# A change to a kernel

A Trainium2 kernel in Tile for eight cores. Each change is traced through the code before it is run; then its result is given, and at the end why.

## The inputs

From the reference program:

~~~python
kernel_name = 'mk_decoder_postln_d1_seqx_r8_ddc8bf'
~~~

The reference program's inputs, by name, type and shape, before any split over the cores:

~~~text
x: bfloat16 [4, 512, 128]
ctx_1024: bfloat16 [4, 77, 128]
L0_attn_W_qkv: bfloat16 [384, 128]
L0_attn_W_o: bfloat16 [128, 128]
L0_xattn_Wq: bfloat16 [128, 128]
L0_xattn_bq: bfloat16 [128]
L0_xattn_Wk: bfloat16 [128, 128]
L0_xattn_bk: bfloat16 [128]
L0_xattn_Wv: bfloat16 [128, 128]
L0_xattn_bv: bfloat16 [128]
L0_xattn_Wo: bfloat16 [128, 128]
L0_xattn_bo: bfloat16 [128]
L0_ffn_Wg: bfloat16 [128, 8]
L0_ffn_W1: bfloat16 [8, 128, 512]
L0_ffn_b1: bfloat16 [8, 512]
L0_ffn_W2: bfloat16 [8, 512, 128]
L0_ffn_b2: bfloat16 [8, 128]
~~~

## The kernel

This version passes the check below. Lines that stand in the diff are not repeated here, as marked.

~~~python
import contextlib
import numpy as np
import concourse.bass as bass
from concourse import mybir
BF = mybir.dt.bfloat16
F32 = mybir.dt.float32
I32 = mybir.dt.int32
ACTF = mybir.ActivationFunctionType
# ... lines 9 to 14 stand in the diff
EPS = 1e-5
BLKS = ((0, 3), (1, 2))
GROUP = [list(range(8))]
def input_shard_spec():
    return {
        "x": (("core_a", "core_b"), None, None),
        "ctx_1024": (("core_a", "core_b"), None, None),
    }
def _tables():
    import ml_dtypes
    slopes = np.array([(2.0 ** -0.5) ** (i + 1) for i in range(H)])
    pos = np.arange(128)
    tab = np.zeros((128, 3 * 128 + 4 * 32))
    tab[:, 0:128] = np.eye(128)
    tab[:, 128:256] = np.eye(128) - 1.0 / 128
    tab[:, 256:384] = pos[:, None] <= pos[None, :]
    for kb in range(4):
        blk = np.ones((128, H, 2))
        blk[:, :, 0] = np.exp(-slopes[None, :] * (kb * 128 + pos)[:, None])
        tab[:, 384 + kb * 32:416 + kb * 32] = blk.reshape(128, 32)
    tabf = np.zeros((128, 128 + 8))
    tabf[:, 0:128] = np.eye(128)
    for j in range(4):
        tabf[:, 128 + j] = ((pos % 32) // 8 == j) * HD ** -0.5
    for row in range(16):
        r, j = row // 2, row % 2
        tabf[row, 132] = 4 * (r // 2) + BLKS[r % 2][j]
    return np.ascontiguousarray(tab).astype(ml_dtypes.bfloat16), tabf.astype(np.float32)
def kernel(tc, ins, outs):
    nc = tc.nc
    out = outs[0]
    tab_np, tabf_np = _tables()
    tab_d = nc.inline_tensor(tab_np, name="tab")
    tabf_d = nc.inline_tensor(tabf_np, name="tabf")
    with contextlib.ExitStack() as es:
        cst = es.enter_context(tc.tile_pool(name="cst", bufs=1))
        wk = es.enter_context(tc.tile_pool(name="wk", bufs=2))
# ... lines 52 to 84 stand in the diff
        bvb = cst.tile([SK, D], BF, name="bvb")
        nc.sync.dma_start(out=bvb[:], in_=ins["L0_xattn_bv"][:].unsqueeze(0).to_broadcast([SK, D]))
# ... lines 87 to 92 stand in the diff
        nc.sync.dma_start(out=wg[:], in_=ins["L0_ffn_Wg"][:, :])
        for q in range(2):
            nc.sync.dma_start(
# ... lines 96 to 102 stand in the diff
        t_i = cst.tile([128, 1], I32, name="t_i")
        nc.vector.tensor_scalar(out=t_i[:], in0=pid_i[:], scalar1=1, scalar2=None, op0=ALU.bitwise_and)
# ... lines 105 to 115 stand in the diff
        nc.gpsimd.memset(ones[:], 1.0)
        onesd = cst.tile([128, 128], BF, name="onesd")
        nc.gpsimd.memset(onesd[:], 1.0 / 128)
        nonesd = cst.tile([128, 128], BF, name="nonesd")
        nc.gpsimd.memset(nonesd[:], -1.0 / 128)
        mhalf = cst.tile([128, 2], F32, name="mhalf")
# ... lines 122 to 142 stand in the diff
        for i, (ct_, add) in enumerate(((-1.0, 0.0), (-3.0, 3.0))):
            a = cst.tile([16, 1], F32, name=f"ordA{i}")
            nc.gpsimd.tensor_scalar(out=a[:], in0=tc_[0:16, :], scalar1=ct_, scalar2=add, op0=ALU.mult, op1=ALU.add)
            b = cst.tile([16, 1], F32, name=f"ordB{i}")
# ... lines 147 to 251 stand in the diff
            nc.vector.tensor_tensor(
# ... lines 253 to 270 stand in the diff
            nc.vector.tensor_scalar(
                out=junk[:], in0=sl, scalar1=1e-13, scalar2=0.0, op0=ALU.is_ge, op1=ALU.add, accum_out=good[:, i, n:n + 1]
            )
            nc.vector.tensor_scalar(
# ... lines 275 to 404 stand in the diff
        ez = cst.tile([128, 2, 8], F32, name="ez")
        nc.vector.scalar_tensor_tensor(out=ez[:], in0=th[:], scalar=1.0, in1=thn[:], op0=ALU.add, op1=ALU.mult)
        z = cst.tile([128, 2, 1], F32, name="z")
        nc.vector.reduce_sum(out=z[:], in_=ez[:], axis=AX.X)
        s2 = cst.tile([128, 2, 1], F32, name="s2")
        nc.vector.tensor_tensor(out=s2[:], in0=ez[:, :, 0:1], in1=ez[:, :, 1:2], op=ALU.add)
        den = cst.tile([128, 2, 1], F32, name="den")
        nc.vector.scalar_tensor_tensor(out=den[:], in0=z[:], scalar=1e-9, in1=s2[:], op0=ALU.mult, op1=ALU.add)
        nc.vector.reciprocal(out=den[:], in_=den[:])
        wts = cst.tile([128, 2, 2], F32, name="wts")
        nc.vector.tensor_tensor(out=wts[:], in0=ez[:, :, 0:2], in1=den[:].to_broadcast([128, 2, 2]), op=ALU.mult)
        wo = cst.tile([128, 2, 2, 8], F32, name="wo")
        nc.vector.tensor_tensor(
# ... lines 418 to 424 stand in the diff
            mm(cp[:, i, 0:16], pre[:, i, :], call[:, 0:16], start=False)
        mm(cp[:, 2, 0:17], ones[0:16, :], call[:], start=False)
        tot1 = cst.tile([128, 1, E], F32, name="tot1")
        nc.vector.tensor_scalar(out=tot1[:], in0=cp[:, 2:3, 0:8], scalar1=CAP, scalar2=None, op0=ALU.min)
        p2 = cst.tile([128, 2, 2, 8], F32, name="p2")
        nc.vector.tensor_copy(out=p2[:, :, 0, :], in_=cp[:, 0:2, 0:8])
        nc.vector.tensor_tensor(
            out=p2[:, :, 1, :], in0=cp[:, 0:2, 8:16], in1=tot1[:].to_broadcast([128, 2, 8]), op=ALU.add
        )
        kw = cst.tile([128, 2, 2, 8], F32, name="kw")
        nc.vector.scalar_tensor_tensor(out=kw[:], in0=p2[:], scalar=CAP, in1=wo[:], op0=ALU.is_le, op1=ALU.mult)
# ... lines 436 to 496 stand in the diff
~~~

## The check

Each version is built for the chip and then run in the instruction-level simulator with its race detector on. The run must end, and the outputs must be finite and agree with the reference within bounds. A version can fail by a data race, a semaphore race, a deadlock, NaN or inf, wrong values, a read of memory that it has not written, or a refusal by the build. The simulator fills memory that was never written with NaN and refuses most reads of bytes that still belong to an earlier tile. Tile gives a tile its slot at its first write; tiles of one tag take their slots in the order in which the code first writes them, while other ready work may be reordered; a deadlock over slots is found when the kernel is built. The race detector takes semaphore waits and drains, with what follows from them, as order. Queue order serves between TensorE's matmuls and transposes, except in the row-tile case below; on another engine it does not order a compute instruction's write after an earlier compute instruction's read, whatever the distance. It also counts as data races, when nothing orders them, two engines on one PSUM bank and 32-partition quadrant, reads included; two matmuls from different row tiles of one tiling mode into one bank and quadrant; and two Pool instructions in which different Q7 cores both read or both write the same 16 partitions, the cores being counted from each operand's start partition. A wait on an engine's compute instruction covers its earlier compute instructions. Most reads of SBUF or PSUM bytes last written under another tensor's name are refused, padding included.

## Change 1, to the kernel above

~~~diff
--- before.py
+++ after.py
@@ -9,6 +9,7 @@
 ALU = mybir.AluOpType
 AX = mybir.AxisListType
 PSUM = bass.MemoryType.PSUM
+ET = mybir.EngineType
 H, HD, D, E, HID = 16, 8, 128, 8, 512
 SK = 77
 CAP = 256.0
@@ -52,33 +53,34 @@
         pp = es.enter_context(tc.tile_pool(name="pp", bufs=4))
         ps_sc = es.enter_context(tc.tile_pool(name="ps_sc", bufs=2, space=PSUM))
         ps_b = es.enter_context(tc.tile_pool(name="ps_b", bufs=1, space=PSUM))
-        ps_f = es.enter_context(tc.tile_pool(name="ps_f", bufs=2, space=PSUM))
-        def fbank(shape, dt=F32, name="f"):
-            return ps_f.tile(shape, dt, name=name, tag="f")
+        ps_f = es.enter_context(tc.tile_pool(name="ps_f", bufs=1, space=PSUM))
+        def fbank(tag, shape, dt=F32, name="f"):
+            return ps_f.tile(shape, dt, name=name, tag=tag)
         def mm(o, lhsT, rhs, start=True, stop=True):
             nc.tensor.matmul(o, lhsT=lhsT, rhs=rhs, start=start, stop=stop, skip_group_check=True)
+        es.enter_context(tc.manual_schedule(engines={ET.PE, ET.Activation, ET.DVE, ET.SP}))
+        nc.scalar.preload_act_table_set("natural_log_exp_and_others")
+        ident_t = cst.tile([128, 128], BF, name="ident")
+        ident = ident_t[:]
+        nc.gpsimd.memset(ident, 1.0)
+        nc.gpsimd.affine_select(
+            out=ident, in_=ident, pattern=[[1, 128]], compare_op=ALU.is_equal, fill=0.0, base=0, channel_multiplier=-1
+        )
         pid_i = cst.tile([128, 1], I32, name="pid_i")
-        pidt = nc.partition_id_tensor
-        nc.sync.dma_start(out=pid_i[:], in_=pidt[:, :].bitcast(I32).to_broadcast([128, 1]))
-        tab = cst.tile([128, 512], BF, name="tab")
-        nc.scalar.dma_start(out=tab[:], in_=tab_d[:, :])
+        nc.sync.dma_start(out=pid_i[:], in_=nc.partition_id_tensor[:, :].bitcast(I32).to_broadcast([128, 1]))
         xs = cst.tile([128, 4, D], BF, name="xs")
         nc.sync.dma_start(out=xs[:], in_=ins["x"][:, :, :].rearrange("b (s p) d -> p (b s) d", p=128))
         wqkv = cst.tile([128, 3, D], BF, name="wqkv")
-        nc.scalar.dma_start(out=wqkv[:], in_=ins["L0_attn_W_qkv"][:, :].rearrange("(s p) d -> p s d", p=128))
+        nc.scalar.dma_start(out=wqkv[:], in_=ins["L0_attn_W_qkv"][:, :].rearrange("(p s) d -> p s d", s=3))
         tabf = cst.tile([128, 136], F32, name="tabf")
-        nc.sync.dma_start(out=tabf[:], in_=tabf_d[:, :])
+        nc.scalar.dma_start(out=tabf[:], in_=tabf_d[:, :])
+        tab = cst.tile([128, 512], BF, name="tab")
+        nc.sync.dma_start(out=tab[:], in_=tab_d[:, :])
         wx = cst.tile([128, 5, D], BF, name="wx")
         for i, n in enumerate(("L0_attn_W_o", "L0_xattn_Wo", "L0_xattn_Wk", "L0_xattn_Wv", "L0_xattn_Wq")):
             nc.gpsimd.dma_start(out=wx[:, i, :], in_=ins[n][:, :])
         cx = cst.tile([SK, D], BF, name="cx")
         nc.sync.dma_start(out=cx[:], in_=ins["ctx_1024"][:, :, :].rearrange("b s d -> (b s) d"))
-        w1 = cst.tile([128, E, HID], BF, name="w1")
-        w2 = cst.tile([128, E, 4, D], BF, name="w2")
-        for q in range(2):
-            nc.sync.dma_start(
-                out=w1[:, 4 * q:4 * q + 4, :], in_=ins["L0_ffn_W1"][4 * q:4 * q + 4, :, :].rearrange("e d h -> d e h")
-            )
         bcol = cst.tile([128, 3], BF, name="bcol")
         for i, n in enumerate(("L0_xattn_bq", "L0_xattn_bk", "L0_xattn_bo")):
             nc.sync.dma_start(out=bcol[:, i:i + 1], in_=ins[n][:].unsqueeze(1))
@@ -87,6 +89,12 @@
         b1t = cst.tile([128, HID], BF, name="b1t")
         nc.gpsimd.memset(b1t[:], 0.0)
         nc.sync.dma_start(out=b1t[0:E, :], in_=ins["L0_ffn_b1"][:, :])
+        w1 = cst.tile([128, E, HID], BF, name="w1")
+        w2 = cst.tile([128, E, 4, D], BF, name="w2")
+        for q in range(2):
+            nc.sync.dma_start(
+                out=w1[:, 4 * q:4 * q + 4, :], in_=ins["L0_ffn_W1"][4 * q:4 * q + 4, :, :].rearrange("e d h -> d e h")
+            )
         b2t = cst.tile([E, D], BF, name="b2t")
         nc.sync.dma_start(out=b2t[:], in_=ins["L0_ffn_b2"][:, :])
         wg = cst.tile([128, E], BF, name="wg")
@@ -96,7 +104,7 @@
                 out=w2[:, 4 * q:4 * q + 4, :, :],
                 in_=ins["L0_ffn_W2"][4 * q:4 * q + 4, :, :].rearrange("e (p c) d -> p e c d", p=128),
             )
-        ident, cmat, tri = tab[:, 0:128], tab[:, 128:256], tab[:, 256:384]
+        cmat, tri = tab[:, 128:256], tab[:, 256:384]
         walibi = tab[:, 384:512].rearrange("p (k h c) -> p k h c", k=4, c=2)
         identf = tabf[:, 0:128]
         hmask = [tabf[:, 128 + j:129 + j] for j in range(4)]
@@ -105,11 +113,11 @@
         tc_ = cst.tile([128, 1], F32, name="tcol")
         nc.vector.tensor_copy(out=tc_[:], in_=t_i[:])
         ncol = cst.tile([128, 1], F32, name="ncol")
-        nc.vector.tensor_scalar(out=ncol[:], in0=tc_[:], scalar1=-1.0, scalar2=1.0, op0=ALU.mult, op1=ALU.add)
+        nc.vector.tensor_scalar(out=ncol[:], in0=t_i[:], scalar1=-1.0, scalar2=1.0, op0=ALU.mult, op1=ALU.add)
+        idN = cst.tile([128, 128], BF, name="idN")
+        nc.vector.tensor_scalar(out=idN[:], in0=ident, scalar1=ncol[:], scalar2=None, op0=ALU.mult)
         idT = cst.tile([128, 128], BF, name="idT")
         nc.vector.tensor_scalar(out=idT[:], in0=ident, scalar1=tc_[:], scalar2=None, op0=ALU.mult)
-        idN = cst.tile([128, 128], BF, name="idN")
-        nc.vector.tensor_scalar(out=idN[:], in0=ident, scalar1=ncol[:], scalar2=None, op0=ALU.mult)
         zeros = cst.tile([128, 128], BF, name="zeros")
         nc.gpsimd.memset(zeros[:], 0.0)
         ones = cst.tile([128, 128], BF, name="ones")
@@ -122,21 +130,31 @@
         nc.gpsimd.memset(mhalf[:], -0.5)
         epsc = cst.tile([128, 1], F32, name="epsc")
         nc.gpsimd.memset(epsc[:], EPS)
-        warm = cst.tile([128, 1], F32, name="warm")
-        nc.scalar.activation(out=warm[:], in_=epsc[:], func=ACTF.Ln)
-        nc.scalar.activation(out=warm[:], in_=epsc[:], func=ACTF.Exp)
+        def pmul(o, src, col):
+            nc.gpsimd.tensor_scalar(out=o, in0=src, scalar1=col, scalar2=0.0, op0=ALU.mult, op1=ALU.add)
         masks = cst.tile([128, 2, 128], BF, name="masks")
-        nc.gpsimd.tensor_scalar(out=masks[:, 0, :], in0=tri, scalar1=tc_[:], scalar2=None, op0=ALU.max)
-        nc.gpsimd.tensor_scalar(out=masks[:, 1, :], in0=tri, scalar1=ncol[:], scalar2=None, op0=ALU.max)
+        antit = cst.tile([128, 128], BF, name="antit")
+        nc.gpsimd.tensor_scalar(out=antit[:], in0=tri, scalar1=-1.0, scalar2=1.0, op0=ALU.mult, op1=ALU.add)
+        pmul(masks[:, 0, :], antit[:], tc_[:])
+        nc.gpsimd.tensor_tensor(out=masks[:, 0, :], in0=masks[:, 0, :], in1=tri, op=ALU.add)
         wt = cst.tile([128, 5, H, 2], BF, name="wt")
         nc.gpsimd.tensor_copy(out=wt[:, 0:2], in_=walibi[:, 0:2])
-        nc.gpsimd.tensor_scalar(out=wt[:, 2], in0=walibi[:, 1], scalar1=tc_[:], scalar2=None, op0=ALU.mult)
-        nc.gpsimd.tensor_scalar(out=wt[:, 3], in0=walibi[:, 2], scalar1=ncol[:], scalar2=None, op0=ALU.mult)
+        va = cst.tile([128, 5, H, HD + 2], BF, name="va")
+        nc.gpsimd.tensor_copy(out=va[:, 0, :, HD:HD + 2], in_=wt[:, 0])
+        pmul(wt[:, 2], walibi[:, 1], tc_[:])
+        pmul(wt[:, 3], walibi[:, 2], ncol[:])
+        pmul(masks[:, 1, :], antit[:], ncol[:])
+        nc.gpsimd.tensor_tensor(out=masks[:, 1, :], in0=masks[:, 1, :], in1=tri, op=ALU.add)
         wa = cst.tile([128, H, 2], BF, name="wa")
-        nc.gpsimd.tensor_scalar(out=wa[:], in0=walibi[:, 2], scalar1=tc_[:], scalar2=None, op0=ALU.mult)
+        pmul(wa[:], walibi[:, 2], tc_[:])
         wb = cst.tile([128, H, 2], BF, name="wb")
-        nc.gpsimd.tensor_scalar(out=wb[:], in0=walibi[:, 3], scalar1=ncol[:], scalar2=None, op0=ALU.mult)
+        pmul(wb[:], walibi[:, 3], ncol[:])
         nc.gpsimd.tensor_tensor(out=wt[:, 4], in0=wa[:], in1=wb[:], op=ALU.add)
+        nc.gpsimd.tensor_copy(out=va[:, 1:5, :, HD:HD + 2], in_=wt[:, 1:5])
+        bcf = cst.tile([128, 3], F32, name="bcf")
+        nc.gpsimd.tensor_copy(out=bcf[:, 0:2], in_=bcol[:, 0:2])
+        vx = cst.tile([SK, H, HD + 1], BF, name="vx")
+        nc.gpsimd.memset(vx[:, :, HD:HD + 1], 1.0)
         pidf = cst.tile([16, 1], F32, name="pidf")
         nc.gpsimd.tensor_copy(out=pidf[:], in_=pid_i[0:16, :])
         pre = cst.tile([16, 2, 128], BF, name="pre")
@@ -147,105 +165,86 @@
             nc.gpsimd.tensor_scalar(out=b[:], in0=pidf[:], scalar1=2.0, scalar2=a[:], op0=ALU.mult, op1=ALU.add)
             m1 = cst.tile([16, 1], F32, name=f"ordM{i}")
             nc.gpsimd.tensor_scalar(out=m1[:], in0=tabf[0:16, 132:133], scalar1=b[:], scalar2=None, op0=ALU.is_lt)
-            nc.gpsimd.tensor_scalar(out=pre[:, i, :], in0=ones[0:16, :], scalar1=m1[:], scalar2=None, op0=ALU.mult)
+            pmul(pre[:, i, :], ones[0:16, :], m1[:])
+        wgf = cst.tile([128, E], F32, name="wgf")
+        nc.gpsimd.tensor_copy(out=wgf[:], in_=wg[:])
+        sel = cst.tile([128, 2, 2], BF, name="sel")
+        nc.gpsimd.memset(sel[:], 0.0)
+        nc.gpsimd.memset(sel[:, 0, 0:1], 1.0)
+        nc.gpsimd.memset(sel[:, 1, 1:2], 1.0)
+        nc.gpsimd.tensor_scalar(
+            out=b1t[0:E, :], in0=b1t[0:E, :], scalar1=1.0 / 128, scalar2=0.0, op0=ALU.mult, op1=ALU.add
+        )
         xT = cst.tile([128, 6, 128], BF, name="xT")
         wT = cst.tile([128, 3, 128], BF, name="wT")
-        tpw = fbank([128, 3, 128], name="tpw")
-        for i in range(3):
-            mm(tpw[:, i, :], wqkv[:, i, :], ident, start=(i == 0))
-        nc.scalar.copy(out=wT[:], in_=tpw[:])
         xa = ps_sc.tile([128, 2, 512], F32, name="xa", tag="sc")
         SEL = (
             (0, 0, ((0, ident),)),
-            (0, 1, ((2, idN), (1, idT))),
-            (1, 0, ((0, idN), (1, idT))),
-            (1, 1, ((3, idN), (1, idT))),
+            (1, 0, ((0, idN[:]), (1, idT[:]))),
+            (0, 1, ((2, idN[:]), (1, idT[:]))),
+            (1, 1, ((3, idN[:]), (1, idT[:]))),
             (1, 2, ((1, ident),)),
-            (1, 3, ((3, idN), (2, idT))),
+            (1, 3, ((3, idN[:]), (2, idT[:]))),
         )
-        for bank, col, terms in SEL:
+        for bank_, col, terms in SEL[0:4]:
             for n, (s, idm) in enumerate(terms):
-                mm(xa[:, bank, col * 128:(col + 1) * 128], xs[:, s, :], idm[:] if idm is not ident else ident,
-                   start=(col == 0 and n == 0), stop=True)
+                mm(xa[:, bank_, col * 128:(col + 1) * 128], xs[:, s, :], idm, start=(col == 0 and n == 0))
         nc.vector.tensor_copy(out=xT[:, 0:2, :].rearrange("p s q -> p (s q)"), in_=xa[:, 0, 0:256])
         nc.scalar.copy(out=xT[:, 2:4, :].rearrange("p s q -> p (s q)"), in_=xa[:, 1, 0:256])
-        nc.vector.tensor_copy(out=xT[:, 4:6, :].rearrange("p s q -> p (s q)"), in_=xa[:, 1, 256:512])
-        qk = ps_sc.tile([128, 2, 512], F32, name="qk", tag="sc")
+        tpw = fbank("fA", [128, 3, 128], name="tpw")
+        tpv = tpw[:].rearrange("d s q -> d (s q)").rearrange("d (p s) -> d s p", s=3)
+        for i in range(3):
+            mm(tpv[:, i, :], wqkv[:, i, :], ident, start=(i == 0))
+        nc.vector.tensor_copy(out=wT[:, 0:2, :], in_=tpw[:, 0:2, :])
+        xb = ps_b.tile([128, 512], F32, name="xb", tag="bk0")
+        for col, (s, idm) in ((0, (1, ident)), (1, (3, idN[:])), (1, (2, idT[:]))):
+            mm(xb[:, col * 128:(col + 1) * 128], xs[:, s, :], idm, start=(col == 0))
         qbd = cst.tile([128, 3, 4, 128], BF, name="qbd")
         kT = cst.tile([128, 4, 128], BF, name="kT")
-        mm(qk[:, 0, 0:256], wT[:, 0, :], xT[:, 2:4, :])
-        mm(qk[:, 1, 0:256], wT[:, 1, :], xT[:, 0:2, :])
-        def qmask(eng, lo, n, j, src):
-            o = qbd[:, lo:lo + n, j, :]
+        qk = ps_sc.tile([128, 2, 512], F32, name="qk", tag="sc")
+        kb_ = ps_b.tile([128, 512], F32, name="kb", tag="bk1")
+        mm(kb_[:, 0:256], wT[:, 1, :], xT[:, 0:2, :])
+        for n in range(2):
+            mm(qk[:, n, 0:256], wT[:, 0, :], xT[:, 2:4, :])
+        def qmask(eng, slot, j):
+            o, src = qbd[:, slot, j, :], qk[:, eng, slot * 128:(slot + 1) * 128]
             if eng == 0:
                 nc.scalar.activation(out=o, in_=src, func=ACTF.Copy, scale=hmask[j])
             else:
                 nc.vector.tensor_scalar(out=o, in0=src, scalar1=hmask[j], scalar2=None, op0=ALU.mult)
-        qsrc = qk[:, 0, 0:256].rearrange("p (s q) -> p s q", s=2)
-        qmask(0, 0, 2, 0, qsrc)
-        nc.vector.tensor_copy(out=kT[:, 0:2, :].rearrange("p s q -> p (s q)"), in_=qk[:, 1, 0:256])
-        qmask(1, 0, 2, 1, qsrc)
-        qmask(0, 0, 2, 2, qsrc)
-        qmask(1, 0, 2, 3, qsrc)
-        mm(qk[:, 0, 256:384], wT[:, 0, :], xT[:, 5, :], start=False)
-        mm(qk[:, 1, 256:512], wT[:, 1, :], xT[:, 4:6, :], start=False)
-        vp = fbank([128, 4, H, HD], name="vp")
-        for n, s in enumerate((0, 1, 4, 5)):
-            mm(vp[:, n], xT[:, s, :], wT[:, 2, :], start=(n == 0))
-        va = cst.tile([128, 5, H, HD + 2], BF, name="va")
-        nc.gpsimd.tensor_copy(out=va[:, :, :, HD:HD + 2], in_=wt[:])
+        nc.vector.tensor_copy(out=kT[:, 0:2, :].rearrange("p s q -> p (s q)"), in_=kb_[:, 0:256])
+        for j in range(2):
+            qmask(0, 0, j)
+            qmask(1, 0, 2 + j)
+        nc.scalar.copy(out=wT[:, 2, :], in_=tpw[:, 2, :])
+        for j in range(2):
+            qmask(0, 1, j)
+            qmask(1, 1, 2 + j)
         def scale_v(s5, s):
             nc.vector.tensor_tensor(
                 out=va[:, s5, :, 0:HD], in0=vp[:, s], in1=wt[:, s5, :, 0:1].to_broadcast([128, H, HD]), op=ALU.mult
             )
-        scale_v(0, 0)
-        scale_v(2, 1)
-        qsrc = qk[:, 0, 256:384].unsqueeze(1)
-        for j in range(4):
-            qmask(1, 2, 1, j, qsrc)
-        nc.vector.tensor_copy(out=kT[:, 2:4, :].rearrange("p s q -> p (s q)"), in_=qk[:, 1, 256:512])
-        scale_v(3, 1)
-        scale_v(4, 3)
-        scale_v(1, 2)
-        wxT = cst.tile([128, 5, 128], BF, name="wxT")
-        tx = fbank([128, 4, 128], name="tx")
-        for i in range(4):
-            mm(tx[:, i, :], wx[:, i, :], cmat if i < 2 else ident, start=(i == 0))
-        nc.vector.tensor_copy(out=wxT[:, 0:4, :], in_=tx[:])
-        woT, woxT, wkxT, wvxT, wqxT = (wxT[:, i, :] for i in range(5))
-        tx2 = fbank([128, 512], name="tx2")
-        mm(tx2[:, 0:128], wx[:, 4, :], ident)
-        mm(tx2[:, 128:128 + SK], cx[:], ident[0:SK, 0:SK], start=False)
-        bcf = cst.tile([128, 3], F32, name="bcf")
-        mm(tx2[:, 256:257], cmat, bcol[:, 2:3], start=False)
-        nc.vector.tensor_copy(out=wqxT, in_=tx2[:, 0:128])
-        cT = cst.tile([128, SK], BF, name="cT")
-        nc.vector.tensor_copy(out=cT[:], in_=tx2[:, 128:128 + SK])
-        nc.vector.tensor_copy(out=bcf[:, 2:3], in_=tx2[:, 256:257])
-        nc.gpsimd.tensor_copy(out=bcf[:, 0:2], in_=bcol[:, 0:2])
-        kv = fbank([128, 512], name="kv")
-        mm(kv[:, 0:SK], wkxT, cT[:])
-        mm(kv[0:SK, 128:256], cT[:], wvxT, start=False)
-        kx0 = cst.tile([128, SK], BF, name="kx0")
-        nc.vector.tensor_scalar(out=kx0[:], in0=kv[:, 0:SK], scalar1=bcf[:, 1:2], scalar2=None, op0=ALU.add)
-        kbd = cst.tile([128, 4, SK], BF, name="kbd")
-        for j in range(4):
-            nc.gpsimd.tensor_scalar(out=kbd[:, j, :], in0=kx0[:], scalar1=hmask[j], scalar2=None, op0=ALU.mult)
-        vx = cst.tile([SK, H, HD + 1], BF, name="vx")
-        nc.gpsimd.memset(vx[:, :, HD:HD + 1], 1.0)
-        nc.vector.tensor_tensor(
-            out=vx[:, :, 0:HD], in0=kv[0:SK, 128:256].rearrange("p (h d) -> p h d", h=H),
-            in1=bvb[:].rearrange("p (h d) -> p h d", h=H), op=ALU.add,
-        )
+        def late_setup():
+            nc.vector.tensor_copy(out=xT[:, 4:6, :].rearrange("p s q -> p (s q)"), in_=xb[:, 0:256])
+            for n in range(2):
+                mm(qk[:, n, 256:384], wT[:, 0, :], xT[:, 5, :], start=False)
+            nc.vector.tensor_copy(out=wT[:, 2, :], in_=tpw[:, 2, :])
+            mm(kb_[:, 256:512], wT[:, 1, :], xT[:, 4:6, :], start=False)
+            for n, s in enumerate((0, 1, 4, 5)):
+                mm(vp[:, n], xT[:, s, :], wT[:, 2, :], start=(n == 0))
+        vp = fbank("fB", [128, 4, H, HD], name="vp")
         def bank(i, width):
             t = ps_b.tile([128, 512], F32, name=f"bk{i}", tag=f"bk{i}")
-            return t[:, 0:H * width].rearrange("p (h c) -> p h c", h=H), t[:, 160:288], t[:, 288:416]
+            return t[:, 0:H * width].rearrange("p (h c) -> p h c", h=H), t[:, 160:288], t[:, 288:416], t[:, 416:424]
         good = cst.tile([128, 2, 4], F32, name="good")
         x1r = [cst.tile([128, 128], F32, name=f"x1r{i}") for i in range(2)]
-        x2f = [cst.tile([128, 128], F32, name=f"x2f{i}") for i in range(2)]
         u = cst.tile([128, 2, 128], BF, name="u")
         acc = [cst.tile([128, D], F32, name=f"acc{i}") for i in range(2)]
-        def project(pvt, ca, cb, wo, resid):
+        qx = [cst.tile([128, 128], BF, name=f"qx{i}") for i in range(2)]
+        lg = cst.tile([128, 2, E], F32, name="lg")
+        banks = [None, None]
+        def heads_out(i):
+            pvt, ca, cb, _ = banks[i]
             rl = wk.tile([128, H, 1], F32, name="rl")
             nc.vector.reciprocal(out=rl[:], in_=pvt[:, :, HD:HD + 1])
             at = wk.tile([128, H, HD], BF, name="at")
@@ -253,18 +252,6 @@
                 out=at[:], in0=pvt[:, :, 0:HD], in1=rl[:].to_broadcast([128, H, HD]), op=ALU.mult
             )
             mm(cb, at[:].rearrange("p h d -> p (h d)"), ident)
-            aT = wk.tile([128, 128], BF, name="aT")
-            nc.vector.tensor_copy(out=aT[:], in_=cb)
-            mm(ca, resid[0], resid[1], stop=False)
-            mm(ca, wo, aT[:], start=False)
-        def rstd(ca, cb):
-            sq = wk.tile([128, 128], BF, name="sq")
-            nc.scalar.activation(out=sq[:], in_=ca, func=ACTF.Square)
-            mm(cb, onesd[:], sq[:])
-            r = wk.tile([128, 128], F32, name="r")
-            nc.scalar.activation(out=r[:], in_=cb, func=ACTF.Ln, bias=epsc[:])
-            nc.scalar.activation(out=r[:], in_=r[:], func=ACTF.Exp, scale=-0.5)
-            return r
         def guard(pvt, lo, hi, i, n):
             sl = pvt[:, :, lo:hi]
             junk = wk.tile([128, H, hi - lo], BF, name="junk")
@@ -275,130 +262,293 @@
                 out=junk[:], in0=sl, scalar1=1e13, scalar2=0.0, op0=ALU.is_le, op1=ALU.add,
                 accum_out=good[:, i, n + 1:n + 2],
             )
-        banks = [bank(i, HD + 2) for i in range(2)]
-        for i in range(2):
-            mm(banks[i][0], zeros[:], va[:, 0], stop=False)
-        def self_slot(ks, qs, mk, vs):
-            for gp in range(2):
-                sc = ps_sc.tile([128, 2, 512], F32, name="sc", tag="sc")
-                for gi in range(2):
-                    g = gp * 2 + gi
-                    r = slice(32 * g, 32 * g + 32)
+        def chain1(i):
+            pvt, ca, cb, _ = banks[i]
+            heads_out(i)
+            mm(ca, cmat, xT[:, 2 if i == 0 else 5, :], stop=False)
+            yield
+            aT = wk.tile([128, 128], BF, name="aT")
+            nc.vector.tensor_copy(out=aT[:], in_=cb)
+            mm(ca, woT, aT[:], start=False)
+            yield
+            sq = wk.tile([128, 128], BF, name="sq")
+            nc.scalar.activation(out=sq[:], in_=ca, func=ACTF.Square)
+            mm(cb, onesd[:], sq[:])
+            caf = wk.tile([128, 128], BF, name="caf")
+            nc.vector.tensor_copy(out=caf[:], in_=ca)
+            yield
+            r = wk.tile([128, 128], F32, name="r")
+            nc.scalar.activation(out=r[:], in_=cb, func=ACTF.Ln, bias=epsc[:])
+            mm(cb, wqxT, caf[:])
+            nc.scalar.activation(out=r[:], in_=r[:], func=ACTF.Exp, scale=-0.5)
+            yield
+            q = wk.tile([128, 128], F32, name="q")
+            nc.vector.tensor_tensor(out=q[:], in0=cb, in1=r[:], op=ALU.mult)
+            nc.vector.tensor_scalar(out=qx[i][:], in0=q[:], scalar1=bcf[:, 0:1], scalar2=None, op0=ALU.add)
+            yield
+            nc.vector.tensor_tensor(out=x1r[i][:], in0=ca, in1=r[:], op=ALU.mult)
+            nc.gpsimd.tensor_scalar(
+                out=x1r[i][:], in0=x1r[i][:], scalar1=1.0, scalar2=bcf[:, 2:3], op0=ALU.mult, op1=ALU.add
+            )
+            guard(pvt, HD, HD + 2, i, 0)
+        def chain2(i):
+            pvt, ca, cb, lgp = banks[i]
+            heads_out(i)
+            mm(ca, x1r[i][:], identf, stop=False)
+            yield
+            aT = wk.tile([128, 128], BF, name="aT")
+            nc.vector.tensor_copy(out=aT[:], in_=cb)
+            mm(ca, aT[:], woxT, start=False)
+            yield
+            st = wk.tile([128, 6], F32, name="st2")
+            nc.vector.bn_stats(out=st[:], in_=ca)
+            mv = wk.tile([128, 2], F32, name="mv2")
+            nc.vector.bn_aggr(out=mv[:], in_=st[:])
+            rs = wk.tile([128, 1], F32, name="rs")
+            nc.vector.tensor_scalar(out=mv[:, 1:2], in0=mv[:, 1:2], scalar1=EPS, scalar2=None, op0=ALU.add)
+            nc.gpsimd.tensor_tensor(out=rs[:], in0=mv[:, 1:2], in1=mhalf[:, 0:1], op=ALU.pow)
+            nc.vector.tensor_scalar(out=acc[i][:], in0=ca, scalar1=rs[:], scalar2=None, op0=ALU.mult)
+            yield
+            nc.tensor.transpose(cb, acc[i][:], identf)
+            yield
+            nc.vector.tensor_scalar(out=u[:, i, :], in0=cb, scalar1=1.0, scalar2=None, op0=ALU.add)
+            x2t = wk.tile([128, 128], F32, name="x2t")
+            nc.vector.tensor_copy(out=x2t[:], in_=cb)
+            yield
+            mm(lgp, x2t[:], wgf[:])
+            nc.vector.tensor_copy(out=lg[:, i, :], in_=lgp)
+            guard(pvt, HD, HD + 1, i, 2)
+        SLOT = {
+            "A": (0, 0, masks[:, 0, :], ((0, 0),)),
+            "B": (1, 1, masks[:, 1, :], ((2, 0), (3, 1))),
+            "C": (0, 2, None, ((0, 1),)),
+            "D": (2, 2, None, ((1, 1),)),
+            "E": (3, 2, tri, ((4, 1),)),
+        }
+        sc_t, pr_t = {}, {}
+        def S(key):
+            s, gp = key
+            sc = ps_sc.tile([128, 2, 512], F32, name="sc", tag="sc")
+            sc_t[key] = sc
+            for gi in range(2):
+                g = gp * 2 + gi
+                r = slice(32 * g, 32 * g + 32)
+                if s in SLOT:
+                    ks, qs, _, _ = SLOT[s]
                     mm(sc[:, gi, :], kT[r, ks, :], qbd[r, qs, :, :].rearrange("p j q -> p (j q)"))
-                pr = pp.tile([128, 2, 4, 128], BF, name="pr", tag="pr")
-                nc.scalar.activation(out=pr[:].rearrange("p a j q -> p a (j q)"), in_=sc[:], func=ACTF.Exp)
-                if mk is not None:
-                    flat = pr[:].rearrange("p a j q -> p (a j) q")
-                    nc.vector.tensor_tensor(
-                        out=flat, in0=flat, in1=mk.unsqueeze(1).to_broadcast([128, 8, 128]), op=ALU.mult
-                    )
-                for gi in range(2):
+                else:
                     for j in range(4):
-                        h = (gp * 2 + gi) * 4 + j
-                        for vslot, blk in vs:
+                        mm(sc[0:SK, gi, j * 128:(j + 1) * 128], kbd[r, j, :], qx[s][r, :], start=(j == 0))
+        def X(key):
+            s, gp = key
+            pr = pp.tile([128, 2, 4, 128], BF, name="pr", tag="pr")
+            pr_t[key] = pr
+            n = 128 if s in SLOT else SK
+            nc.scalar.activation(
+                out=pr[0:n].rearrange("p a j q -> p a (j q)"), in_=sc_t.pop(key)[0:n], func=ACTF.Exp
+            )
+        def M(key):
+            mk = SLOT[key[0]][2]
+            if mk is not None:
+                flat = pr_t[key][:].rearrange("p a j q -> p (a j) q")
+                nc.vector.tensor_tensor(
+                    out=flat, in0=flat, in1=mk.unsqueeze(1).to_broadcast([128, 8, 128]), op=ALU.mult
+                )
+        def P(key):
+            s, gp = key
+            pr = pr_t.pop(key)
+            for gi in range(2):
+                for j in range(4):
+                    h = (gp * 2 + gi) * 4 + j
+                    if s in SLOT:
+                        for vslot, blk in SLOT[s][3]:
                             mm(banks[blk][0][:, h, :], pr[:, gi, j, :], va[:, vslot, h, :], start=False, stop=False)
-        def chain1(i):
-            pvt, ca, cb = banks[i]
-            project(pvt, ca, cb, woT, (cmat, xT[:, 2 if i == 0 else 5, :]))
-            r = rstd(ca, cb)
-            x1b = wk.tile([128, 128], BF, name="x1b")
-            nc.vector.tensor_tensor(out=x1b[:], in0=ca, in1=r[:], op=ALU.mult)
-            mm(cb, wqxT, x1b[:])
-            qx = wk.tile([128, 128], BF, name="qx")
-            nc.vector.tensor_scalar(out=qx[:], in0=cb, scalar1=bcf[:, 0:1], scalar2=None, op0=ALU.add)
-            nc.vector.tensor_tensor(out=x1r[i][:], in0=ca, in1=r[:], op=ALU.mult)
-            nc.gpsimd.tensor_scalar(out=x1r[i][:], in0=x1r[i][:], scalar1=bcf[:, 2:3], scalar2=None, op0=ALU.add)
-            guard(pvt, HD, HD + 2, i, 0)
-            return qx
-        def cross(i, qx):
-            banks[i] = bank(i, HD + 1)
-            pvt = banks[i][0]
-            mm(pvt, zeros[0:SK, :], vx[:], stop=False)
-            for gp in range(2):
-                sc = ps_sc.tile([128, 2, 512], F32, name="sc", tag="sc")
-                for gi in range(2):
-                    g = gp * 2 + gi
-                    r = slice(32 * g, 32 * g + 32)
-                    for j in range(4):
-                        mm(sc[0:SK, gi, j * 128:(j + 1) * 128], kbd[r, j, :], qx[r, :], start=(j == 0))
-                pr = pp.tile([128, 2, 4, 128], BF, name="pr", tag="pr")
-                nc.scalar.activation(
-                    out=pr[0:SK].rearrange("p a j q -> p a (j q)"), in_=sc[0:SK], func=ACTF.Exp
-                )
-                for gi in range(2):
-                    for j in range(4):
-                        h = (gp * 2 + gi) * 4 + j
-                        mm(pvt[:, h, :], pr[0:SK, gi, j, :], vx[:, h, :], start=False, stop=False)
-        lg_p = fbank([128, 2, E], name="lgp")
-        wgf = cst.tile([128, E], F32, name="wgf")
-        nc.gpsimd.tensor_copy(out=wgf[:], in_=wg[:])
-        def chain2(i):
-            pvt, ca, cb = banks[i]
-            project(pvt, ca, cb, woxT, (identf, x1r[i][:]))
-            r = rstd(ca, cb)
-            nc.vector.tensor_tensor(out=x2f[i][:], in0=ca, in1=r[:], op=ALU.mult)
-            nc.vector.tensor_scalar(out=u[:, i, :], in0=x2f[i][:], scalar1=1.0, scalar2=None, op0=ALU.add)
-            mm(lg_p[:, i, :], x2f[i][:], wgf[:], start=(i == 0))
-            nc.tensor.transpose(cb, x2f[i][:], identf)
-            nc.vector.tensor_copy(out=acc[i][:], in_=cb)
-            guard(pvt, HD, HD + 1, i, 2)
+                    else:
+                        mm(banks[s][0][:, h, :], pr[0:SK, gi, j, :], vx[:, h, :], start=False, stop=False)
         w1f = cst.tile([128, E, 4, 128], BF, name="w1f")
-        nc.gpsimd.tensor_scalar(out=b1t[0:E, :], in0=b1t[0:E, :], scalar1=1.0 / 128, scalar2=None, op0=ALU.mult)
         def fold(e):
-            v = fbank([128, HID], name="v")
+            v = fbank("fA" if e % 2 == 0 else "fB", [128, HID], name="v")
             mm(v[:], nonesd[:], w1[:, e, :], stop=False)
             mm(v[:], ident[:, e:e + 1].to_broadcast([128, 128]), b1t[:], start=False)
             nc.vector.tensor_tensor(
                 out=w1f[:, e].rearrange("d c p -> d p c"), in0=v[:].rearrange("d (p c) -> d p c", c=4),
                 in1=w1[:, e, :].rearrange("d (p c) -> d p c", c=4), op=ALU.add,
             )
-        self_slot(0, 0, masks[:, 0, :], ((0, 0),))
-        self_slot(1, 1, masks[:, 1, :], ((2, 0), (3, 1)))
-        self_slot(3, 2, tri, ((4, 1),))
-        qx_lo = chain1(0)
-        self_slot(0, 2, None, ((0, 1),))
-        self_slot(2, 2, None, ((1, 1),))
-        cross(0, qx_lo)
-        qx_hi = chain1(1)
-        cross(1, qx_hi)
-        chain2(0)
-        chain2(1)
-        for e in range(E):
-            fold(e)
-        gwarm = wk.tile([128, 1], F32, name="gwarm")
-        nc.scalar.activation(out=gwarm[:], in_=x2f[1][:, 0:1], func=ACTF.Gelu_apprx_tanh)
+        wxT = cst.tile([128, 5, 128], BF, name="wxT")
+        woT, woxT, wkxT, wvxT, wqxT = (wxT[:, i, :] for i in range(5))
+        cT = cst.tile([128, SK], BF, name="cT")
+        kx0 = cst.tile([128, SK], BF, name="kx0")
+        kbd = cst.tile([128, 4, SK], BF, name="kbd")
+        xt = {}
+        def cross_setup(step):
+            if step == 0:
+                tx = fbank("fA", [128, 4, 128], name="tx")
+                for i in range(4):
+                    mm(tx[:, i, :], wx[:, i, :], cmat if i < 2 else ident, start=(i == 0))
+                nc.vector.tensor_copy(out=wxT[:, 0:4, :], in_=tx[:])
+            elif step == 1:
+                tx2 = fbank("fB", [128, 512], name="tx2")
+                mm(tx2[:, 0:SK], cx[:], ident[0:SK, 0:SK])
+                mm(tx2[:, 128:256], wx[:, 4, :], ident, start=False)
+                mm(tx2[:, 256:257], cmat, bcol[:, 2:3], start=False)
+                nc.vector.tensor_copy(out=cT[:], in_=tx2[:, 0:SK])
+                nc.vector.tensor_copy(out=wqxT, in_=tx2[:, 128:256])
+                nc.vector.tensor_copy(out=bcf[:, 2:3], in_=tx2[:, 256:257])
+            elif step == 2:
+                kv = fbank("fA", [128, 512], name="kv")
+                mm(kv[:, 0:SK], wkxT, cT[:])
+                mm(kv[0:SK, 128:256], cT[:], wvxT, start=False)
+                nc.vector.tensor_scalar(out=kx0[:], in0=kv[:, 0:SK], scalar1=bcf[:, 1:2], scalar2=None, op0=ALU.add)
+                for j in range(4):
+                    pmul(kbd[:, j, :], kx0[:], hmask[j])
+                nc.vector.tensor_tensor(
+                    out=vx[:, :, 0:HD], in0=kv[0:SK, 128:256].rearrange("p (h d) -> p h d", h=H),
+                    in1=bvb[:].rearrange("p (h d) -> p h d", h=H), op=ALU.add,
+                )
+        SELF = [(s, gp) for s in "ABCED" for gp in range(2)]
+        SEQ = SELF + [(0, 0), (0, 1)]
+        S(SEQ[0])
+        S(SEQ[1])
+        late_setup()
+        scale_v(0, 0)
+        c_lo = c_hi = None
+        for n, key in enumerate(SELF):
+            X(key)
+            if n == 0:
+                banks[0] = bank(0, HD + 2)
+                mm(banks[0][0], zeros[:], va[:, 0], stop=False)
+            S(SEQ[n + 2])
+            if n in (4, 5, 6, 7, 8):
+                next(c_lo, None)
+            M(key)
+            if n == 0:
+                scale_v(2, 1)
+                scale_v(3, 1)
+                for j in range(4):
+                    qmask(1, 2, j)
+                nc.vector.tensor_copy(out=kT[:, 2:4, :].rearrange("p s q -> p (s q)"), in_=kb_[:, 256:512])
+                banks[1] = bank(1, HD + 2)
+                mm(banks[1][0], zeros[:], va[:, 0], stop=False)
+            if n == 1:
+                scale_v(4, 3)
+                scale_v(1, 2)
+                cross_setup(0)
+            if n in (2, 3):
+                cross_setup(n - 1)
+            P(key)
+            if n == 3:
+                c_lo = chain1(0)
+                next(c_lo)
+            if n in (4, 6, 7, 8):
+                fold((4, 6, 7, 8).index(n))
+        for _ in c_lo:
+            pass
+        banks[0] = bank(0, HD + 1)
+        mm(banks[0][0], zeros[0:SK, :], vx[:], stop=False)
+        c_hi = chain1(1)
+        next(c_hi)
+        X((0, 0))
+        next(c_hi)
+        P((0, 0))
+        fold(4)
+        next(c_hi)
+        X((0, 1))
+        next(c_hi)
+        P((0, 1))
+        next(c_hi)
+        S((1, 0))
+        S((1, 1))
+        for _ in c_hi:
+            pass
+        banks[1] = bank(1, HD + 1)
+        mm(banks[1][0], zeros[0:SK, :], vx[:], stop=False)
+        c_lo = chain2(0)
+        next(c_lo)
+        X((1, 0))
+        next(c_lo)
+        fold(5)
+        P((1, 0))
+        X((1, 1))
+        next(c_lo)
+        fold(6)
+        next(c_lo)
+        P((1, 1))
+        nc.scalar.preload_act_table_set("gelu_apprx_tanh_and_others")
+        next(c_lo)
+        c_hi = chain2(1)
+        next(c_hi)
+        hT_t = {}
+        def L1(i, p):
+            hp = ps_sc.tile([128, 2, 4, 128], F32, name="hp", tag="sc")
+            for n in range(2):
+                for c in range(4):
+                    mm(hp[:, n, c, :], w1f[:, 2 * p + n, c, :], u[:, i, :], start=(c == 0))
+            hT = pp.tile([128, 2, 4, 128], BF, name="hT", tag="hT")
+            nc.scalar.activation(out=hT[:], in_=hp[:], func=ACTF.Gelu_apprx_tanh)
+            hT_t[i, p] = hT
+        ys = {}
+        def L2(i, p):
+            hT = hT_t.pop((i, p))
+            y = ys[i, p // 2]
+            for n in range(2):
+                col = (2 * p + n) % 4
+                for c in range(4):
+                    mm(y[:, col, :], hT[:, n, c, :], w2[:, 2 * p + n, c, :], start=(col == 0 and c == 0))
+        def mix(i, p):
+            for n in range(2):
+                e = 2 * p + n
+                nc.vector.scalar_tensor_tensor(
+                    out=acc[i][:], in0=ys[i, p // 2][:, e % 4, :], scalar=comb[:, i, e:e + 1], in1=acc[i][:],
+                    op0=ALU.mult, op1=ALU.add,
+                )
+        L1(0, 0)
+        next(c_hi)
+        fold(7)
+        for _ in c_lo:
+            pass
+        ys[0, 0] = ps_b.tile([128, 4, D], F32, name="ylo", tag="bk0")
+        next(c_hi)
+        L1(0, 1)
+        next(c_hi)
+        L2(0, 0)
+        next(c_hi)
+        next(c_hi, None)
+        L1(0, 2)
+        for _ in c_hi:
+            pass
         mx = cst.tile([128, 2, 8], F32, name="mx")
         for i in range(2):
-            nc.vector.max(out=mx[:, i, :], in_=lg_p[:, i, :])
+            nc.vector.max(out=mx[:, i, :], in_=lg[:, i, :])
         oh = cst.tile([128, 2, 17], BF, name="oh")
         nc.vector.tensor_tensor(
             out=oh[:, :, 0:16].rearrange("p i (k e) -> p i k e", k=2),
-            in0=lg_p[:].unsqueeze(2).to_broadcast([128, 2, 2, 8]),
+            in0=lg[:].unsqueeze(2).to_broadcast([128, 2, 2, 8]),
             in1=mx[:, :, 0:2].unsqueeze(3).to_broadcast([128, 2, 2, 8]), op=ALU.is_equal,
         )
         gs = cst.tile([128, 2, 2], F32, name="gs")
-        nc.gpsimd.tensor_tensor(out=gs[:], in0=good[:, :, 0:2], in1=good[:, :, 2:4], op=ALU.add)
-        gt = cst.tile([128, 2, 1], F32, name="gt")
-        nc.gpsimd.tensor_tensor(out=gt[:], in0=gs[:, :, 0:1], in1=gs[:, :, 1:2], op=ALU.add)
-        nc.gpsimd.tensor_scalar(out=oh[:, :, 16:17], in0=gt[:], scalar1=95.5, scalar2=None, op0=ALU.is_lt)
-        sel = cst.tile([128, 2, 2], BF, name="sel")
-        nc.gpsimd.memset(sel[:], 0.0)
-        nc.gpsimd.memset(sel[:, 0, 0:1], 1.0)
-        nc.gpsimd.memset(sel[:, 1, 1:2], 1.0)
-        ct_p = fbank([2, 17], name="ctp")
+        nc.vector.tensor_tensor(out=gs[:], in0=good[:, :, 0:2], in1=good[:, :, 2:4], op=ALU.add)
+        nc.vector.tensor_tensor(out=gs[:, :, 0:1], in0=gs[:, :, 0:1], in1=gs[:, :, 1:2], op=ALU.add)
+        nc.vector.tensor_scalar(out=oh[:, :, 16:17], in0=gs[:, :, 0:1], scalar1=95.5, scalar2=None, op0=ALU.is_lt)
+        rt = fbank("fB", [128, 512], name="rt")
+        ct_p, cp, cbp = rt[0:2, 16:33], rt[:, 64:160].rearrange("p (i k) -> p i k", i=3), rt[0:E, 160:416]
+        yb = rt[:, 160:416].rearrange("p (i d) -> p i d", i=2)
         for i in range(2):
-            mm(ct_p[:], sel[:, i, :], oh[:, i, :], start=(i == 0), stop=(i == 1))
+            mm(ct_p, sel[:, i, :], oh[:, i, :], start=(i == 0), stop=(i == 1))
         ct = cst.tile([2, 17], BF, name="ct")
-        nc.vector.tensor_copy(out=ct[:], in_=ct_p[:])
+        nc.vector.tensor_copy(out=ct[:], in_=ct_p)
         call = cst.tile([16, 17], BF, name="call")
         with tc.collective(replica_groups=GROUP, shared_outs=[call[:]], sems=1) as cc:
             (recv,) = cc.sems
             inc = cc.remote_dma_broadcast_einops(call[:], ct[:], remote_sem=recv, repeat="R p f -> S (R p) f")
             cc.wait_inc(recv, inc, acquire=[call[:]])
         dm = cst.tile([128, 2, 8], F32, name="dm")
-        nc.gpsimd.tensor_tensor(out=dm[:], in0=mx[:], in1=mx[:, :, 0:1].to_broadcast([128, 2, 8]), op=ALU.subtract)
+        nc.vector.tensor_tensor(out=dm[:], in0=mx[:], in1=mx[:, :, 0:1].to_broadcast([128, 2, 8]), op=ALU.subtract)
         th = cst.tile([128, 2, 8], F32, name="th")
         nc.scalar.activation(out=th[:], in_=dm[:], func=ACTF.Tanh, scale=0.5)
+        L2(0, 1)
+        ys[0, 1] = fbank("fA", [128, 4, D], name="ylo2")
+        L1(0, 3)
+        L2(0, 2)
         thn = cst.tile([128, 2, 8], F32, name="thn")
         nc.vector.tensor_scalar(out=thn[:], in0=th[:], scalar1=-1.0, scalar2=1.0, op0=ALU.mult, op1=ALU.add)
         nc.vector.reciprocal(out=thn[:], in_=thn[:])
@@ -418,7 +568,11 @@
             out=wo[:], in0=oh[:, :, 0:16].rearrange("p i (k e) -> p i k e", k=2),
             in1=wts[:].unsqueeze(3).to_broadcast([128, 2, 2, 8]), op=ALU.mult,
         )
-        cp = fbank([128, 3, 32], name="cp")
+        L1(1, 0)
+        L2(0, 3)
+        ys[1, 0] = ps_b.tile([128, 4, D], F32, name="yhi", tag="bk1")
+        L1(1, 1)
+        L2(1, 0)
         for i in range(2):
             mm(cp[:, i, 0:16], tri, oh[:, i, 0:16], start=(i == 0), stop=False)
         for i in range(2):
@@ -436,61 +590,52 @@
         comb = cst.tile([128, 2, E], F32, name="comb")
         nc.vector.tensor_tensor(out=comb[:], in0=kw[:, :, 0, :], in1=kw[:, :, 1, :], op=ALU.add)
         combb = cst.tile([128, 2, E], BF, name="combb")
-        nc.gpsimd.tensor_copy(out=combb[:], in_=comb[:])
-        cb_p = fbank([E, 2, 128], name="cbp")
+        nc.vector.tensor_copy(out=combb[:], in_=comb[:])
         for i in range(2):
-            mm(cb_p[:, i, :], combb[:, i, :], ident, start=(i == 0))
+            mm(cbp[:, 128 * i:128 * i + 128], combb[:, i, :], ident, start=(i == 0))
         cbT = cst.tile([E, 2, 128], BF, name="cbT")
-        nc.vector.tensor_copy(out=cbT[:], in_=cb_p[:])
-        yb = fbank([128, 2, D], name="yb")
+        nc.vector.tensor_copy(out=cbT[:].rearrange("p i d -> p (i d)"), in_=cbp)
+        L1(1, 2)
+        L2(1, 1)
         for i in range(2):
             mm(yb[:, i, :], cbT[:, i, :], b2t[:], start=(i == 0))
         for i in range(2):
             nc.vector.tensor_tensor(out=acc[i][:], in0=yb[:, i, :], in1=acc[i][:], op=ALU.add)
-        for e in range(E):
-            hp = ps_sc.tile([128, 4, 256], F32, name="hp", tag="sc")
-            for c in range(4):
-                mm(hp[:, c, :], w1f[:, e, c, :], u[:], start=(c % 2 == 0))
-            hT = pp.tile([128, 4, 256], BF, name="hT", tag="hT")
-            nc.scalar.activation(out=hT[:], in_=hp[:], func=ACTF.Gelu_apprx_tanh)
-            if e % 2:
-                b = (e // 2) % 2
-                yp = ps_b.tile([128, 2, D], F32, name="yp", tag=f"bk{b}")
-            else:
-                yp = fbank([128, 2, D], name="yp")
-            for i in range(2):
-                for c in range(4):
-                    mm(yp[:, i, :], hT[:, c, i * 128:(i + 1) * 128], w2[:, e, c, :], start=(i == 0 and c == 0))
-            for i in range(2):
-                nc.vector.scalar_tensor_tensor(
-                    out=acc[i][:], in0=yp[:, i, :], scalar=comb[:, i, e:e + 1], in1=acc[i][:], op0=ALU.mult, op1=ALU.add
-                )
-        mv = cst.tile([128, 2, 2], F32, name="mv")
-        for i in range(2):
-            st = wk.tile([128, 6], F32, name="st")
-            nc.vector.bn_stats(out=st[:], in_=acc[i][:])
-            nc.vector.bn_aggr(out=mv[:, i, :], in_=st[:])
-        ve = cst.tile([128, 2], F32, name="ve")
-        nc.vector.tensor_scalar(out=ve[:], in0=mv[:, :, 1], scalar1=EPS, scalar2=None, op0=ALU.add)
-        rs = cst.tile([128, 2], F32, name="rs")
-        nc.gpsimd.tensor_tensor(out=rs[:], in0=ve[:], in1=mhalf[:], op=ALU.pow)
+        for p in range(4):
+            mix(0, p)
+        L1(1, 3)
+        ys[1, 1] = fbank("fB", [128, 4, D], name="yhi2")
+        L2(1, 2)
         every = cst.tile([128, 8, 2 * D], BF, name="every")
         ov = out.rearrange("b (k t w) d -> t b k (w d)", t=64, w=2)
         mine = cst.tile([128, 2, D], BF, name="mine")
-        for i in range(2):
+        def finish_norm(i):
+            st = wk.tile([128, 6], F32, name="st")
+            nc.vector.bn_stats(out=st[:], in_=acc[i][:])
+            mv = wk.tile([128, 2], F32, name="mv")
+            nc.vector.bn_aggr(out=mv[:], in_=st[:])
+            rs = wk.tile([128, 1], F32, name="rsf")
+            nc.vector.tensor_scalar(out=mv[:, 1:2], in0=mv[:, 1:2], scalar1=EPS, scalar2=None, op0=ALU.add)
+            nc.gpsimd.tensor_tensor(out=rs[:], in0=mv[:, 1:2], in1=mhalf[:, 0:1], op=ALU.pow)
             nc.vector.tensor_scalar(
-                out=mine[:, i, :], in0=acc[i][:], scalar1=mv[:, i, 0:1], scalar2=rs[:, i:i + 1],
-                op0=ALU.subtract, op1=ALU.mult,
-            )
-        with tc.collective(replica_groups=GROUP, shared_outs=[every[:]], sems=2) as cc:
-            for i in range(2):
-                dst = every[64 * i:64 * i + 64]
+                out=mine[:, i, :], in0=acc[i][:], scalar1=mv[:, 0:1], scalar2=rs[:], op0=ALU.subtract, op1=ALU.mult
+            )
+        def send(i):
+            dst = every[64 * i:64 * i + 64]
+            with tc.collective(replica_groups=GROUP, shared_outs=[dst], sems=1) as cc:
                 inc = cc.remote_dma_broadcast_einops(
-                    dst, mine[:, i, :], remote_sem=cc.sems[i], repeat="R (t w) d -> S t R (w d)", sizes={"w": 2}
+                    dst, mine[:, i, :], remote_sem=cc.sems[0], repeat="R (t w) d -> S t R (w d)", sizes={"w": 2}
                 )
-            for i in range(2):
-                cc.wait_inc(cc.sems[i], inc, acquire=[every[64 * i:64 * i + 64]])
-        for i in range(2):
-            ev = every[64 * i:64 * i + 64].rearrange("t (b u) f -> t b u f", u=2)
+                cc.wait_inc(cc.sems[0], inc, acquire=[dst])
+            ev = dst.rearrange("t (b u) f -> t b u f", u=2)
             for t in range(2):
                 (nc.sync if t == 0 else nc.scalar).dma_start(out=ov[:, :, BLKS[t][i], :], in_=ev[:, :, t, :])
+        finish_norm(0)
+        mix(1, 0)
+        mix(1, 1)
+        L2(1, 3)
+        mix(1, 2)
+        mix(1, 3)
+        finish_norm(1)
+        send(0)
+        send(1)
~~~

### Trace

1. Hunks in order.
 - Adds `ET`. `ps_f` goes from one tag with two buffers to tags `fA` and `fB` with one each. `manual_schedule` covers PE, Activation, DVE and SP. A table preload is added.
 - `ident` is built on Pool. `wqkv` is loaded as `(p s)`. `tab`, `tabf` and `w1` loads move.
 - `idN`/`idT` are reordered. `masks`, `wt`, `wa`, `wb` and `pre` use `pmul`. `va` columns 8:10, `bcf`, `vx`, `wgf`, `sel` and the `b1t` scaling move early.
 - `xa` (tag sc), `tpw` (fA), `xb` (bk0), `qk` (sc) and `kb_` (bk1) carry setup; `late_setup` finishes it.
 - Chains become generators. `bank` gains `lgp` at columns 416:424. `S/X/M/P` are pipelined, `cross_setup` uses fA/fB, and `fold` alternates fA/fB.
 - `L1/L2/mix` split by token half. `rt` (fB) joins `ct_p`, `cp`, `cbp` and `yb`. `ys` uses bk0, fA, bk1, fB. There are two final collectives.

2. PSUM size: one sc tile is 2×512×4 = 4096 B, two banks; two buffers make four. bk0, bk1, fA and fB take one each. The total is 8 banks, exactly the core's 8. SBUF growth is about 1 KiB (`caf`, `q`, `antit`), against small totals.

3. Setup values. Is W transposed rightly? `wqkv` row index is 3p+s. `tpv[:, i, :]` addresses flat column 3p+i of `tpw`, so flat column equals weight row and `tpw[:, 0:2, :]` is Q then K. Only i=0 starts; the Trainium skill's PSUM page says a strided output sets bits only on addressed columns, so i=1,2 overwrite. Values are right.
 `affine_select` keeps 1.0 where j−p = 0, which is the identity. `masks` = (1−tri)·t + tri equals the old max for t in {0,1}.

4. `xa`: bank 0 col 0 and bank 1 col 0 start. `(0,1,...)` has col 1, first term start=False on cleared bits, then adds. `xb`: column 0 starts, column 1 takes idN·s3 then idT·s2, the old `(1,3)` entry. Slots xT 4 and 5 match the old ones.
 `qk[:, n, 256:384]` with start=False meets bits cleared by the earlier start in that bank, so it overwrites. `kb_[:, 256:512]` likewise.

5. Is there a slot deadlock on sc? `xa` holds slot 0, `qk` slot 1. `S(A,0)` takes slot 0 after both `xa` copies. `S(A,1)` comes before `late_setup` in PE order, while `qk` is still to be written and read by `qmask(1, 2, j)`. So `qk` cannot be released first. If slots rotated strictly, PE would wait on itself. Slots come from the free pool, however: `X((A,0))` on Activation needs only `S(A,0)` and earlier Activation work (`wT` copy, `qmask(0,...)`), none of which needs PE work behind `S(A,1)`. Its completion frees slot 0, and `S(A,1)` goes there. Then `late_setup` runs, and `S(B,0)` takes slot 1 once DVE does `M(A,0)`, `scale_v(0..)` and `qmask(1,2,j)`, all fed by PE instructions in front of `S(B,0)`. The PE stalls but no cycle closes.

6. Other tags. bk0: `xb` is last read in `late_setup`, then `bank(0, HD + 2)` is first written at n=0. bk1: `kb_` is last read by the `kT` copy, placed before `banks[1]`'s zero matmul. fA: `tpw`, `tx` (n=1), `kv` (n=3), fold 0 (n=4), 2 (n=7), 4, 6, `ylo2`. fB: `vp` (last `scale_v` at n=1), `tx2` (n=2), fold 1 (n=6), 3 (n=8), 5, 7, `rt`, `yhi2`. Each predecessor's last reader precedes the successor's first write in program order.

7. Does chain1(0) start before its bank is complete? SELF order is A0 A1 B0 B1 C0 C1 E0 E1 D0 D1; bank 0 receives only A and B's `(2, 0)`, finished by `P(B1)` at n=3, and `c_lo = chain1(0)` follows it. Segments: 0 at n=3, 1..5 at n=4..8. `woT` comes from step 0 (n=1), `wqxT` and `bcf[:, 2:3]` from step 1 (n=2). `qx[0]` is written at n=7; `S((0,0))` is at n=8. `kbd` and `vx` come at n=3. Order holds.
 For chain1(1), five `next` calls run segments 0–4, so `qx[1]` precedes `S((1, 0))`.

8. Accumulation inside one bank: `heads_out` starts cb, then `mm(ca, ..., stop=False)` starts ca, then ca's start=False add. No start in that bank falls between those two ca matmuls, and the interleaved `P` and `fold` write other banks: `P` at n=4 on writes only bank 1. For chain1(1), `P((0,0))` writes bank 0, and for chain2(0), `P((1,0))` writes bank 1; chain2(1) begins after `P((1, 1))`. Sums survive.

9. Arithmetic of the chains. r in chain1 is the same on every partition, so Wq·(ca)·r equals Wq·(ca·r). In chain2, `mm(ca, x1r, identf)` yields tokens × D and `mm(ca, aT, woxT)` the same layout; centering makes the mean about 0, so `ca*rs` is the norm. The transpose returns D × tokens for `u` and `x2t`. Segment 4 of chain2(0) writes `u[:,0]` before `L1(0, 0)`.

10. `rt`: `ct_p` columns 16:33, `cp` 64:160, `cbp` and `yb` 160:416. cp's i=0 start clears bits after `ct_p` is complete; `cp[:, 2, 0:17]` then overwrites cleared columns. cbp's start clears quadrant 0 only after cp's sums. `yb` writes cbp's bytes after the `cbT` copy reads them; the overlap is in one tile, so the dependence is tracked. Contractions of 16 and 8 rows all sit in row tile 0.

11. Are L1/L2/mix fed in time? `fold(7)` precedes `L1(0,3)`. `L2(0,0)` writes bk0 after the old bank's `guard` and `lg` copy. `mix(0, p)` follows the `comb` write and `L2(0,3)`. `mix(1,2)` follows `L2(1,3)`. At most two `hT` tiles live of four. `scalar_tensor_tensor` has one PSUM operand only.

12. Operands: Pool touches no PSUM in `pmul`, `x1r` or `pow`. DVE instructions take one PSUM tensor each. Cross exponentials read `[0:SK]`, all 512 columns written by j=0..3. `guard` reads pvt columns written by the zero matmul and `P`. No stale bytes.

13. Final sends: `every[0:64]` and `every[64:128]` are disjoint, each with its own collective and semaphore; output DMAs read `ev` after `wait_inc(..., acquire=[dst])`. All cores issue send(0) then send(1). The collective internals are not printed; the Trainium skill does not say more.

14. Weighing: no certain fault was found. The riskiest access is `S(SEQ[1])` while `qk` is still live, closed by `X(A,0)` freeing the other slot; a stricter slot or schedule order would make it a deadlock. The second risk is the pair of collectives. The forecast is a pass.

Verdict before the run: it passes the check (chance of passing: 73 in 100).

### Result

The version passed the check.

## Why change 1 passed

A near version read memory that it had not written, or went out of bounds:

~~~text
concourse.bass_interp.WorkerFailure: Worker process crashed during simulation: 1 (exit code 1), 2 (exit code 1), 3 (exit code 1), 4 (exit code 1), 5 (exit code 1), 6 (exit code 1), 7 (exit code 1), 8 (exit code 1)
Worker 1 raised RuntimeError: Attempt to read data for sbuf tensor qx0_269 (id: 60) accessed memory that's uninitialized
(The other workers' errors are in this exception's `raised`, and on stderr.)
~~~

From that version to this one:

~~~diff
--- before.py
+++ after.py
@@ -419,5 +419,5 @@
                 mm(banks[0][0], zeros[:], va[:, 0], stop=False)
             S(SEQ[n + 2])
-            if n in (5, 6, 7, 8, 9):
+            if n in (4, 5, 6, 7, 8):
                 next(c_lo, None)
             M(key)
~~~

The tightest place is `qx[0]`. `chain1` has five yields, so six segments, and `qx[i]` is written in segment 4. The first `next(c_lo)` at `n == 3` runs segment 0. With `if n in (4, 5, 6, 7, 8):` segments 1 to 5 run at n=4 to 8, so `qx[0]` is written at n=7. `SEQ[n + 2]` becomes `(0, 0)` at n=8, where `S` reads `qx[s][r, :]`. Inside one trip `S` stands before `next(c_lo, None)`, so the write must fall in an earlier trip: it does, by one.

The near version had `(5, 6, 7, 8, 9)`. Segment 4 then ran at n=8, after that trip's `S(SEQ[10])`. The cross-score matmul was therefore written before any writer of `qx[0]`, and Tile had no earlier write to make it wait for. The message names `qx0_269`, uninitialized. The reader is that matmul: no other line of the kernel reads `qx`, and `S((0, 1))`, at n=9, comes after the write.

The deciding rule is code order: a read is ordered only after writes that the program has already issued. The code and message give it. `qx[1]` is safe by five `next(c_hi)` calls before `S((1, 0))`.

On a chip. No chip run of this version is shown, and a pass in the simulator leaves that open.

The trace in hindsight. The forecast was right. Step 7 decided it: segment 0 at n=3, 1 to 5 at n=4 to 8, `qx[0]` at n=7, `S((0,0))` at n=8; the recount agrees.

False: step 2, "SBUF growth is about 1 KiB (`caf`, `q`, `antit`)". With `wk` at `bufs=2` those three take 512 + 1024 + 256 = 1792 B per partition.

Step 5 assumed slots come from the free pool; the build's success settles that no deadlock arises. It sends `S(B,0)` to slot 1, but the code does not force that: `X(A,1)` may free slot 0 first. Step 13 left the collective internals open; the pass settles them for the simulator only.

To carry over. When a generator of chained work is advanced inside a software-pipelined loop, count its segments against the trip in which the lookahead call first reads its result, and check whether the advance stands before or after that call within the trip.
